# A change to a kernel

A Trainium2 kernel in raw Bass. Each change is traced through the code before it is run; then its result is given, and at the end why.

## The inputs

From the reference program:

~~~python
kernel_name = 'mk_prb_d1_jaxref_r4_178fbd'
_drawn_inputs = setup_inputs
def setup_inputs(seed: int=0):
    np.random.seed(seed)
    _w = jnp.asarray
    def _L0_attn_setup():
        import jax, jax.numpy as jnp
        import numpy as np
        B, T, DM = (4, 512, 256)
        H, DK, DV = (16, 64, 64)
        key = jax.random.key(seed)
        ks = jax.random.split(key, 6)
        s = 0.02
        x = jax.random.normal(ks[0], (B, T, DM), dtype=jnp.float32)
        Wq = jax.random.normal(ks[1], (H, DM, DK), dtype=jnp.float32) * s
        Wk = jax.random.normal(ks[2], (H, DM, DK), dtype=jnp.float32) * s
        Wv = jax.random.normal(ks[3], (H, DM, DV), dtype=jnp.float32) * s
        Wo = jax.random.normal(ks[4], (H * DV, DM), dtype=jnp.float32) * s
        bo = jnp.zeros((DM,), dtype=jnp.float32)
        return {'x': x, 'Wq': Wq, 'Wk': Wk, 'Wv': Wv, 'Wo': Wo, 'bo': bo}
    _L0_attn_in = _L0_attn_setup()
    def _L0_ffn_setup():
        import jax, jax.numpy as jnp
        import numpy as np
        B, S, D = (2, 512, 256)
        I = 128
        E = 16
        TOP_K = 2
        def _mlp(x, wg, wu, wd):
            return jnp.einsum('bsi,id->bsd', jax.nn.silu(x @ wg) * (x @ wu), wd)
        key = jax.random.key(seed)
        ks = jax.random.split(key, 10)
        sc_d = 1.0 / np.sqrt(D)
        sc_i = 1.0 / np.sqrt(I)
        return {'x': jax.random.normal(ks[0], (B, S, D), dtype=jnp.float32), 'gate_w': jax.random.normal(ks[1], (D, E), dtype=jnp.float32) * sc_d, 'gate_b': jnp.zeros((E,), dtype=jnp.float32), 'shared_wg': jax.random.normal(ks[2], (D, I), dtype=jnp.float32) * sc_d, 'shared_wu': jax.random.normal(ks[3], (D, I), dtype=jnp.float32) * sc_d, 'shared_wd': jax.random.normal(ks[4], (I, D), dtype=jnp.float32) * sc_i, 'experts_wg': jax.random.normal(ks[5], (E, D, I), dtype=jnp.float32) * sc_d, 'experts_wu': jax.random.normal(ks[6], (E, D, I), dtype=jnp.float32) * sc_d, 'experts_wd': jax.random.normal(ks[7], (E, I, D), dtype=jnp.float32) * sc_i}
    _L0_ffn_in = _L0_ffn_setup()
    _d = {'L0_attn_x': _L0_attn_in['x'], 'L0_attn_Wq': _L0_attn_in['Wq'], 'L0_attn_Wk': _L0_attn_in['Wk'], 'L0_attn_Wv': _L0_attn_in['Wv'], 'L0_attn_Wo': _L0_attn_in['Wo'], 'L0_attn_bo': _L0_attn_in['bo'], 'L0_ffn_gate_w': _L0_ffn_in['gate_w'], 'L0_ffn_gate_b': _L0_ffn_in['gate_b'], 'L0_ffn_shared_wg': _L0_ffn_in['shared_wg'], 'L0_ffn_shared_wu': _L0_ffn_in['shared_wu'], 'L0_ffn_shared_wd': _L0_ffn_in['shared_wd'], 'L0_ffn_experts_wg': _L0_ffn_in['experts_wg'], 'L0_ffn_experts_wu': _L0_ffn_in['experts_wu'], 'L0_ffn_experts_wd': _L0_ffn_in['experts_wd']}
    _x0 = _d['L0_attn_x']
    _d['L0_attn_x'] = jax.random.normal(jax.random.fold_in(jax.random.key(seed), 1), (16, 512, 256), dtype=_x0.dtype)
    del _x0
    return _d
def setup_inputs(seed=0):
    import zlib
    import numpy as np
    out = dict(_drawn_inputs(seed))
    spreads = {'L0_attn_bo': (0.0, 0.379), 'L0_ffn_gate_b': (0.0, 0.1)}
    factors = {'L0_attn_Wq': 8.0, 'L0_attn_Wk': 8.0, 'L0_attn_Wv': 5.061, 'L0_attn_Wo': 5.084}
    for name, (base, spread) in spreads.items():
        noise = np.random.default_rng([zlib.crc32(name.encode()), seed]).standard_normal(out[name].shape)
        drawn = base * np.exp(spread * noise) if base else spread * noise
        out[name] = jnp.asarray(drawn.astype(out[name].dtype))
    for name, factor in factors.items():
        out[name] = (out[name] * factor).astype(out[name].dtype)
    return out
~~~

## The kernel

This version passes the check below. Parts that the changes do not touch are left out, as marked.

~~~python
from contextlib import ExitStack
import numpy as np
import concourse.bass as bass
from concourse import mybir
F32 = mybir.dt.float32
F32R = mybir.dt.float32r
BF16 = mybir.dt.bfloat16
I32 = mybir.dt.int32
ALU = mybir.AluOpType
ACT = mybir.ActivationFunctionType
AX = mybir.AxisListType
P = 128
B, T, D = 16, 512, 256
H, DK = 16, 64
E, FF = 16, 128
KD = D // P
QT = T // P
NTOK = B * T
TT = NTOK // P
PAIRS = H // 2
HALVES = 2
HI, LO = 0, 1
SCALE = DK ** -0.5
EPS = 1e-5
MASKED = 1e30
SLOT_TILE = 256
# ... lines 27 to 29 left out
WPART = KD * FF
WROW = 3 * WPART
# ... lines 32 to 35 left out
FLEX_AT = 229344 - 32 * 1024
# ... lines 37 to 41 left out
DOWN_COLS = slice(2 * WPART, 3 * WPART)
def stage_a(nc, ins, dram, keep):
    with ExitStack() as ctx:
        def sb(name, shape, dt=F32):
            return ctx.enter_context(nc.sbuf_tensor("a_" + name, shape, dt))
        def pb(name, shape, dt=F32):
# ... lines 48 to 54 stand in the diff
        for r in range(DEEP):
            at = nc.sbuf_base
            xn.append(sb(f"xn{r}", [P, QT, D]))
            turned.append(nc.alloc_sbuf_tensor_at(f"a_turned{r}", [P, QT, D], F32R, offset=at))
        xt = [sb(f"xt{r}", [P, KD, T]) for r in range(2)]
        stats = [sb(f"stats{r}", [P, QT, 6]) for r in range(2)]
        mean_var = [sb(f"mean_var{r}", [P, QT, 2]) for r in range(2)]
        std = [sb(f"std{r}", [P, QT]) for r in range(2)]
        rstd = [sb(f"rstd{r}", [P, QT]) for r in range(2)]
# ... lines 64 to 83 stand in the diff
        wv_src = ins["L0_attn_Wv"].rearrange("h (k p) d -> k p h d", p=P)
        wo_src = ins["L0_attn_Wo"].rearrange("(j p) n -> p j n", p=P)
        wqk, wv, wo, shared = keep["wqk"], keep["wv"], keep["wo"], keep["shared"]
        probs = keep["gates"]
        def stage_view(n):
            return staged[:, n * H * DK:(n + 1) * H * DK].rearrange("p (h d) -> p h d", h=H)
        loads = []
        for src, which in ((wq_src, 0), (wk_src, 1)):
            for k in range(KD):
                loads.append((src[k], stage_view(len(loads)),
                              [wqk[:, :, which, hl, k, :].rearrange("p j (h d) -> p j h d", h=2) for hl in range(2)]))
# ... lines 95 to 102 stand in the diff
            @block.sync
            def _(sp):
                def load_x(b):
                    if b >= DEEP:
                        sp.wait_ge(xn_done, b - DEEP + 1)
                    sp.dma_start(x_in[b % DEEP][:, :, :], x_src[b]).then_inc(x_loaded[b % DEEP], DMA)
                def store(b):
                    sp.wait_ge(xn_done, b + 1)
                    sp.dma_start(dram["xn"][b], xn[b % DEEP][:, :, :]).then_inc(xn_stored[b % DEEP], DMA)
# ... lines 112 to 118 left out
                for b in range(B):
                    store(b)
                    if b < len(loads):
                        sp.dma_start(loads[b][1], loads[b][0]).then_inc(stage_loaded[b], DMA)
                    if b + DEEP < B:
                        load_x(b + DEEP)
                    if b == len(loads):
                        for n, name in enumerate(("wg", "wu", "wd")):
# ... lines 127 to 130 left out
                            sp.dma_start(to, src).then_inc(stage_loaded[len(loads)], DMA)
                for r in range(DEEP):
                    sp.wait_ge(xn_stored[r], B // DEEP * DMA)
            @block.gpsimd
            def _(pool):
                pool.memset(ident[:, :], 0.0).then_inc(made, 1)
                pool.memset(eps[:, :], EPS).then_inc(made, 1)
                pool.memset(keep["mask"][:, :], 0.0).then_inc(made, 1)
                pool.wait_ge(made, 3)
                pool.affine_select(out=ident[:, :], in_=ident[:, :], compare_op=ALU.not_equal, fill=1.0, base=0,
# ... lines 141 to 153 stand in the diff
                    act.wait_ge(mean_done, b + 1)
                    act.activation(std[b % 2][:, :], mean_var[b % 2][:, :, 1], ACT.Sqrt, bias=eps[:, 0:1]
                                   ).then_inc(std_done, 1)
                def take_xt(b):
                    for k in range(KD):
                        act.wait_ge(xt_ready, b * KD + k + 1)
                        if b >= 2:
                            act.wait_ge(lg_ready, b - 1)
                        act.activation(xt[b % 2][:, k, :], xt_ps[b % 2][:, k, :], ACT.Copy).then_inc(xt_out, 1)
# ... lines 163 to 172 stand in the diff
                for b in range(B):
# ... lines 174 to 186 stand in the diff
                    dve.wait_ge(x_loaded[b % DEEP], (b // DEEP + 1) * DMA)
                    if b >= 2:
                        dve.wait_ge(std_done, b - 1)
                    for q in range(QT):
                        last = dve.bn_stats(stats[b % 2][:, q, :], x_in[b % DEEP][:, q, :])
                    last.then_inc(stats_done, 1)
                    dve.wait_ge(stats_done, b + 1)
                    for q in range(QT):
                        last = dve.bn_aggr(mean_var[b % 2][:, q, :], stats[b % 2][:, q, :])
                    last.then_inc(mean_done, 1)
                def normalise(b):
                    dve.wait_ge(std_done, b + 1)
                    dve.reciprocal(rstd[b % 2][:, :], std[b % 2][:, :]).then_inc(rstd_done, 1)
                    if b >= DEEP:
                        dve.wait_ge(xn_stored[b % DEEP], b // DEEP * DMA)
                        dve.wait_ge(xt_ready, (b - DEEP + 1) * KD)
                    dve.wait_ge(rstd_done, b + 1)
                    for q in range(QT):
                        last = dve.tensor_scalar(xn[b % DEEP][:, q, :], x_in[b % DEEP][:, q, :], mean_var[b % 2][:, q, 0:1],
                                                 rstd[b % 2][:, q:q + 1], ALU.subtract, ALU.mult)
                    last.then_inc(xn_done, 1)
# ... lines 208 to 224 stand in the diff
                def transposes(b):
# ... lines 226 to 231 stand in the diff
                                                turned[b % DEEP][:, q, k * P:(k + 1) * P], keep["ident_r"][:, :])
                        last.then_inc(xt_ready, 1)
# ... lines 234 to 252 stand in the diff
            return ctx.enter_context(nc.sbuf_tensor("d_" + name, shape, dt))
        def sem(name):
# ... lines 255 to 266 stand in the diff
        bias = sb("bias", [P, QT, 2])
        total = {31: sb("total31", [P, 4]), 20: sb("total20", [P, 4])}
        inverse = {31: sb("inverse31", [P, 4]), 20: sb("inverse20", [P, 4])}
        base = [sb(f"base{r}", [P, QT, D]) for r in range(2)]
        normal = sb("normal", [P, QT, D], F32R)
# ... lines 272 to 277 left out
        xt = flex("xt", [P, HALVES, KD, SLOT_TILE], F32R, 0)
# ... lines 279 to 285 left out
        gates = keep["gates"]
# ... lines 287 to 296 left out
        before = flex("before", [P, P], BF16, 116)
# ... lines 298 to 302 left out
        small = {name: nc.alloc_sbuf_tensor_at("d_" + name, [P, E], I32 if name.endswith("_i") else F32,
                                               offset=FLEX_AT + 125 * 256 + 64 * n)
                 for n, name in enumerate(("rank_i", "rank_of_e", "padded_i", "padded", "ends", "offset", "row_i", "row"))}
        assert nc.sbuf_base <= FLEX_AT, nc.sbuf_base
# ... lines 307 to 312 stand in the diff
        base_loaded = [sem(f"base_loaded{r}") for r in range(2)]
        normal_loaded, bo_loaded = sem("normal_loaded"), sem("bo_loaded")
# ... lines 315 to 344 left out
        UNITS = B * PAIRS
        STEPS = range(-3, UNITS + 4)
        NTH = {(3, 0): 0, (3, 1): 1, (1, 0): 2, (1, 1): 3, (2, 0): 4, (2, 1): 5, (0, 0): 6, (0, 1): 7}
        FILL = {3: 0, 1: 1, 20: 2}
        PARTS = {3: ((3, 0),), 1: ((1, 0),), 20: ((2, 0), (0, 3))}
# ... lines 350 to 353 left out
        FIRST_TICK = FIRST_SCATTER + 2 * B + 5
        TICKS, at = {}, [(u, part) for u in range(FIRST_TICK, UNITS) for part in range(2) ]
# ... lines 356 to 358 left out
        LATE = B - 2
        ITEMS, waiting = [], [(b, q) for b in range(LATE) for q in range(QT)]
        for u in range(LAST_TICK + 2, UNITS + 4):
            due = [(b, u - (b * PAIRS - 2)) for b in range(LATE, B) if 0 <= u - (b * PAIRS - 2) < QT]
            ITEMS += [(u, *item) for item in due]
            for _ in range(2 - len(due)):
                if waiting and u >= waiting[0][0] * PAIRS + 12:
                    ITEMS.append((u, *waiting.pop(0)))
        ITEM = {(b, q): m for m, (_, b, q) in enumerate(ITEMS)}
        def half(r):
            return slice(r * DK, (r + 1) * DK)
        def there(kind, u):
            if kind in ("s3", "s1", "s20"):
                return 0 <= u + 1 < UNITS
            if kind in ("k", "q", "v"):
                return 0 <= u + 2 < UNITS
# ... lines 375 to 381 stand in the diff
        def tick(u, part):
            n = TICKS.get((u, part))
            if n is None:
                return {}
            return {kind: n - back for kind, back in (("dn", 2), ("gu", 1), ("xt", 0)) if 0 <= n - back < SLOT_TILES}
# ... lines 387 to 396 left out
        def emptied(kind, r, u):
            if kind[0] == "t":
                return t_out[r], 3 * u + FILL[int(kind[1:])] + 1
            if kind in ("s3", "s1", "s20"):
                last = {"s3": 3, "s1": 1, "s20": 0}[kind]
                return s_out, 8 * (u + 1) + NTH[last, r] + 1
# ... lines 403 to 409 stand in the diff
        banks, held, taken = {}, [None] * 8, 0
        for u in STEPS:
            for kind, r, t in order(u):
                at = taken % 8
                banks[kind, r, t] = at, held[at] and emptied(*held[at])
# ... lines 415 to 418 left out
        with nc.Block() as block:
            @block.sync
            def _(sp):
# ... lines 422 to 428 left out
                def load_base(b, part):
                    two = slice(part * 2, part * 2 + 2)
# ... lines 431 to 437 stand in the diff
                def clear(n):
                    rows_of = P * ZERO_COLS // D
# ... lines 440 to 447 left out
                def load_pack(e, n):
                    if e == 0 and n == 0:
                        sp.wait_ge(experts_known, 1)
                    if e >= 3 and n == 0:
                        sp.wait_ge(pack_stored[e % 3], e // 3 * HALVES * DMA)
# ... lines 453 to 461 left out
                def load_slots(t):
                    if t == 0:
                        for r in range(2):
                            sp.wait_ge(queued[r], B * QT * DMA)
# ... lines 466 to 550 left out
                for r in range(2):
                    sp.wait_ge(stored[r], B // 2 * 2 * DMA)
            @block.tensor
            def _(pe):
                def take(kind, u, r=0):
                    at, free = banks[kind, r, u]
                    if free is not None:
                        pe.wait_ge(*free)
# ... lines 559 to 565 stand in the diff
                            last = pe.matmul(to[:, :], wqk[:, n % PAIRS, "qk".index(kind), wa, k, :],
                                             xnt[n // PAIRS % 2][:, xb, k, :], start=first,
                                             stop=(k == KD - 1 and (wa, xb) == PASSES[-1]))
                            first = False
                    last.then_inc(p_ready, 1)
                def project_v(u):
                    to, n = take("v", u), (u + 2) // 2
                    b, cols = n // 4, slice(n % 4 * 2 * P, (n % 4 + 1) * 2 * P)
                    for t in range(2):
                        tok = u % 2 * 2 + t
                        for k in range(KD):
                            for xa, wb in PASSES:
                                last = pe.matmul(to[:, t * 2 * P:(t + 1) * 2 * P], xnt[b % 2][:, xa, k, tok * P:(tok + 1) * P],
                                                 wv[:, wb, k, cols], start=(k == 0 and (xa, wb) == PASSES[0]),
                                                 stop=(k == KD - 1 and (xa, wb) == PASSES[-1]))
                    last.then_inc(v_ready, 1)
                def transposes(fill, u):
# ... lines 583 to 585 left out
                    for i, at in PARTS[fill]:
                        for h in range(2):
                            for j in range(i + 1):
                                for r in range(2):
                                    off = (h * slots + at + j) * DK
                                    last = pe.transpose(to[r][:, off:off + DK].bitcast(F32R),
                                                        moved[half(r), i, h, j * P:(j + 1) * P], ident[half(r), half(r)])
                    last.then_inc(t_ready, 1)
                def scores(fill, u):
                    to, r = [take(f"s{fill}", u, h) for h in range(2)], (u + 1) % 2
                    pe.wait_ge(p_out, 2 * (u + 1) + 2)
                    for i, at in PARTS[fill]:
                        cols = (i + 1) * P
                        for n, (qa, kb) in enumerate(PASSES):
                            for h in range(2):
                                last = pe.matmul(to[h][:, at * P:at * P + cols], qs[r][qa][half(h), i * P:(i + 1) * P],
                                                 ks[r][kb][half(h), 0:cols], start=(n == 0), stop=(n == len(PASSES) - 1))
                    last.then_inc(s_ready, 1)
                def weigh(u):
# ... lines 605 to 608 left out
                    for fill, parts in PARTS.items():
                        for i, at in parts:
                            for j in range(i + 1):
                                for h in range(2):
                                    col = u % 2 * P + h * DK
                                    last = pe.matmul(to[half(h), i * P:(i + 1) * P], v[u // 2 % 2][:, j, col:col + DK],
                                                     probs_t[fill][:, h, at + j, :], start=(j == 0), stop=(j == i))
                    last.then_inc(w_ready, 1)
                def project_out(u):
# ... lines 618 to 623 left out
                    for s in range(2):
                        cols = slice((pair * 2 + s) * P, (pair * 2 + s + 1) * P)
                        for j in range(GROUP):
                            for n, (oa, wb) in enumerate(PASSES):
                                last = pe.matmul(to[:, s * D:(s + 1) * D], out_t[g % 2][oa][:, j, cols],
                                                 wo[:, wb, g % 4 * GROUP + j, :], start=(j == 0 and n == 0),
                                                 stop=(j == GROUP - 1 and n == len(PASSES) - 1 and not adds))
                        if adds:
                            for n, (ha, wb) in enumerate(PASSES):
                                last = pe.matmul(to[:, s * D:(s + 1) * D], hs[:, ha, cols], shared[:, wb, DOWN_COLS],
                                                 start=False, stop=(n == len(PASSES) - 1))
                    last.then_inc(o_ready, 1)
                def expand(kind, u):
                    to, b = take(kind, u), u // PAIRS
                    n = 0
                    for k in range(KD):
                        for wa, xb in PASSES:
                            n += 1
                            last = pe.matmul(to[:, :], shared[:, wa, (gate_cols if kind == "gate" else up_cols)(k)],
# ... lines 643 to 649 stand in the diff
                        for q in range(QT):
                            last = pe.transpose(to[:, q * P:(q + 1) * P].bitcast(F32R), normal[:, q, k * P:(k + 1) * P],
                                                ident[:, :])
                        last.then_inc(n_ready, 1)
                def count(kind, u):
                    flat = both[:, :, :].rearrange("p t e -> p (t e)")
                    pe.wait_ge(both_ready, 1)
                    for n in range(2):
                        last = pe.matmul(take(f"{kind}{n}", u)[:, :], (ones_b if kind == "sum" else before)[:, :],
                                         flat[:, n * T:(n + 1) * T], start=True, stop=True)
                    last.then_inc(sums_ready if kind == "sum" else ranks_ready, 1)
                def slot_down(t):
                    to = take("dn", t)
                    pe.wait_ge(slot_done, t + 1)
                    for s in range(SUB):
                        for n, (ha, wb) in enumerate(PASSES):
                            last = pe.matmul(to[:, s * D:(s + 1) * D], slot_hs[:, ha, s * P:(s + 1) * P],
                                             w[t % 3][:, wb, DOWN_COLS], start=(n == 0), stop=(n == len(PASSES) - 1))
                    last.then_inc(y_ready, 1)
                def slot_expand(t):
# ... lines 670 to 672 left out
                    for part, cols in enumerate((gate_cols, up_cols)):
                        n = 0
                        for k in range(KD):
                            for wa, xb in PASSES:
                                n += 1
                                last = pe.matmul(to[:, part * SLOT_TILE:(part + 1) * SLOT_TILE], w[t % 3][:, wa, cols(k)],
# ... lines 679 to 731 left out
            def _(act):
                def take_probs(fill, u):
                    act.wait_ge(t_ready, 3 * u + FILL[fill] + 1)
                    slots = probs_t[fill].shape[2]
                    act.activation(probs_t[fill][:, :, :, half(0)], bank(f"t{fill}", u)[:, 0:2 * slots * DK].rearrange(
                        "p (h j n) -> p h j n", h=2, n=DK), ACT.Copy).then_inc(t_out[0], 1)
                def exponential(i, h, n):
                    at, which = NTH[i, h], 31 if i in (3, 1) else 20
                    act.wait_ge(s_out, 8 * n + at + 1)
                    part = probs[:, i, h, 0:(i + 1) * P]
                    act.activation(part, part, ACT.Exp, bias=bias[:, i, h:h + 1], scale=-1.0,
                                   accum_out=total[which][:, at % 4:at % 4 + 1]).then_inc(exp_done, 1)
# ... lines 744 to 753 left out
                def split_out(u):
                    g = u // GROUP
                    act.wait_ge(w_ready, u + 1)
                    act.activation(out_t[g % 2][HI][:, u % GROUP, :], bank("w", u)[:, :], ACT.Copy).then_inc(w_hi, 1)
                def gate(u):
                    act.wait_ge(gate_ready, u // PAIRS + 1)
                    if u // PAIRS:
# ... lines 761 to 769 stand in the diff
                    act.activation(hs[:, HI, :], hid[:, :], ACT.Copy).then_inc(hs_hi, 1)
                def split_pack(e):
                    act.wait_ge(pack_loaded[e % 3], (e // 3 + 1) * 3 * DMA)
                    act.activation(w[e % 3][:, HI, :], raw[e % 3][:, :], ACT.Copy).then_inc(pack_hi, 1)
# ... lines 774 to 779 left out
                def slot_gate(t):
# ... lines 781 to 783 left out
                    act.activation(slot_hid[:, :], bank("gu", t)[:, 0:SLOT_TILE], ACT.Tanh, scale=0.5).then_inc(slot_tanh, 1)
                def split_xt(t):
                    act.wait_ge(xt_ready, t + 1)
                    act.activation(xt[:, HI, :, :].rearrange("p k n -> p (k n)"), bank("xt", t)[:, :], ACT.Copy
                                   ).then_inc(xt_hi, 1)
# ... lines 789 to 794 stand in the diff
                        split_out(u - 1)
                    if attends:
# ... lines 797 to 843 left out
            def _(dve):
# ... lines 845 to 885 left out
                def gate(u):
                    dve.wait_ge(tanh_done, u // PAIRS + 1)
                    dve.scalar_tensor_tensor(hid[:, :], hid[:, :], 1.0, bank("gate", u)[:, :], ALU.add, ALU.mult
                                             ).then_inc(gated_done, 1)
                def widen(u):
                    dve.wait_ge(up_ready, u // PAIRS + 1)
                    dve.wait_ge(gated_done, u // PAIRS + 1)
# ... lines 893 to 901 stand in the diff
                def then(instruction):
                    steps[0] += 1
                    instruction.then_inc(route_step, 1)
                    dve.wait_ge(route_step, steps[0])
                by_e = lambda value: value[:, :, None].broadcast_to([P, TT, E])
                flat = lambda value: value[:, :, :].rearrange("p t e -> p (t e)")
                rank_of_e, padded, padded_i, ends, offset = (small[n] for n in ("rank_of_e", "padded", "padded_i", "ends",
# ... lines 909 to 920 left out
                def spot_of(n):
                    then(dve.tensor_tensor(work[:, :, :], chosen[n][:, :, :], spots[:, :, :], ALU.mult))
                def slot_of(n):
                    then(dve.tensor_reduce(mark[:, :], work[:, :, :], AX.X, ALU.add))
                    then(dve.tensor_copy(keep["slot"][n][:, :], mark[:, :]))
# ... lines 926 to 931 stand in the diff
                    elif (u, late) in ((0, 1), (2, 1)):
                        n = u // 2
                        then(dve.tensor_reduce(best[n][:, :], gates[:, :, :], AX.X, ALU.max))
# ... lines 935 to 948 left out
                    elif (u, late) == (SUMS_AT, 1):
                        dve.wait_ge(sums_ready, 1)
                        for n in range(2):
                            dve.tensor_copy(flat(tile_sum)[:, n * T:(n + 1) * T], bank(f"sum{n}", u)[:, :]).then_inc(sums_out, 1)
# ... lines 953 to 1000 left out
                def slot_gate(t):
                    dve.wait_ge(slot_tanh, t + 1)
                    dve.scalar_tensor_tensor(slot_hid[:, :], slot_hid[:, :], 1.0, bank("gu", t)[:, 0:SLOT_TILE], ALU.add,
                                             ALU.mult).then_inc(slot_gated, 1)
                def slot_widen(t):
                    dve.wait_ge(slot_gated, t + 1)
                    dve.scalar_tensor_tensor(slot_hid[:, :], slot_hid[:, :], 0.5, bank("gu", t)[:, SLOT_TILE:2 * SLOT_TILE],
                                             ALU.mult, ALU.mult).then_inc(slot_hidden, 1)
                def split_xt(t):
                    dve.wait_ge(xt_hi, t + 1)
                    dve.tensor_tensor(xt[:, LO, :, :].rearrange("p k n -> p (k n)"), bank("xt", t)[:, :],
                                      xt[:, HI, :, :].bitcast(F32).rearrange("p k n -> p (k n)"), ALU.subtract
                                      ).then_inc(xt_done, 1)
# ... lines 1014 to 1017 left out
                def add_routed(m, n):
                    _, b, q = ITEMS[m]
# ... lines 1020 to 1025 left out
                            dve.wait_ge(base_made, b * QT + q + 1)
                    else:
                        dve.wait_ge(first_added, m + 1)
# ... lines 1029 to 1034 stand in the diff
                    if attends:
                        take_probs(3, u)
                        take_probs(1, u)
# ... lines 1038 to 1093 left out
            def _(pool):
# ... lines 1095 to 1116 left out
                def gather_weights(t):
                    if t == 0:
                        for r in range(3):
                            pool.wait_ge(pack_stored[r], (E - r + 2) // 3 * HALVES * DMA)
                    if t >= 3:
                        pool.wait_ge(y_ready, t - 2)
                    pool.indirect_dma_start(
# ... lines 1124 to 1126 left out
                        bounds_check=E * P - 1, oob_is_err=False).then_inc(weights_loaded[t % 3], DMA)
                def gather_rows(m):
                    _, b, q = ITEMS[m]
                    if m == 0:
                        for r in range(2):
                            pool.wait_ge(queued[r], B * QT * DMA)
# ... lines 1133 to 1135 left out
                    for n in range(2):
                        col = b * QT + q
                        pool.indirect_dma_start(
                            out=rows[m % 4 // 2][:, m % 2 * 2 + n, :], out_offset=None, in_=dram["routed"][:, :],
                            in_offset=bass.IndirectOffsetOnAxis(ap=keep["slot"][n][:, col:col + 1], axis=0),
                            bounds_check=SLOTS - 1, oob_is_err=False).then_inc(gathered[m % 4], DMA)
                def normalise(i, h, n):
                    at, which = NTH[i, h], 31 if i in (3, 1) else 20
                    pool.wait_ge(inverse_done, 2 * n + 1 + at // 4)
# ... lines 1145 to 1150 stand in the diff
                pool.memset(before[:, :], 1.0).then_inc(made, 1)
                pool.iota(small["rank_i"][:, :], pattern=[[-1, E]], base=E, channel_multiplier=0).then_inc(made, 1)
                pool.iota(tile_i[:, :], pattern=[[SLOT_TILE, SLOT_TILES]], base=0, channel_multiplier=0).then_inc(made, 1)
# ... lines 1154 to 1184 left out
def program(nc, ins, out):
    with ExitStack() as ctx:
        def sb(name, shape, dt=F32):
            return ctx.enter_context(nc.sbuf_tensor(name, shape, dt))
        dram = {
            "xn": nc.dram_tensor("xn_rows", [B, P, QT, D], F32).ap(),
# ... lines 1191 to 1195 left out
        keep = {
            "ident_r": sb("ident_r", [P, P], F32R),
            "mask": sb("mask", [P, T]),
            "wqk": sb("wqk_all", [P, PAIRS, 2, HALVES, KD, P], F32R),
            "wv": sb("wv_all", [P, HALVES, KD, H * DK], F32R),
            "wo": sb("wo_all", [P, HALVES, PAIRS, D], F32R),
            "shared": sb("shared_all", [P, HALVES, WROW], F32R),
            "weight": [sb(f"weight{n}", [P, TT]) for n in range(2)],
# ... lines 1204 to 1209 stand in the diff
NAMES = ["L0_attn_x", "L0_attn_Wq", "L0_attn_Wk", "L0_attn_Wv", "L0_attn_Wo", "L0_attn_bo", "L0_ffn_gate_w",
         "L0_ffn_gate_b", "L0_ffn_shared_wg", "L0_ffn_shared_wu", "L0_ffn_shared_wd", "L0_ffn_experts_wg",
         "L0_ffn_experts_wu", "L0_ffn_experts_wd"]
def kernel(**inputs):
# ... lines 1214 to 1217 left out
    for name in NAMES:
        a = np.ascontiguousarray(inputs[name])
        arrays[f"in_{name}"] = a
        ins[name] = nc.dram_tensor(f"in_{name}", a.shape, mybir.dt.from_np(a.dtype), kind="ExternalInput").ap()
# ... lines 1222 to 1225 left out
~~~

## The check

Each version is built for the chip and then run in the instruction-level simulator with its race detector on. The run must end, and the outputs must be finite and agree with the reference within bounds. A version can fail by a data race, a semaphore race, a deadlock, NaN or inf, wrong values, a read of memory that it has not written, or a refusal by the build. The simulator fills memory that was never written with NaN and refuses most reads of bytes that still belong to an earlier tile. The race detector takes semaphore waits and drains, with what follows from them, as order. Queue order serves between TensorE's matmuls and transposes, except in the row-tile case below; on another engine it does not order a compute instruction's write after an earlier compute instruction's read, whatever the distance. It also counts as data races, when nothing orders them, two engines on one PSUM bank and 32-partition quadrant, reads included; two matmuls from different row tiles of one tiling mode into one bank and quadrant; and two Pool instructions in which different Q7 cores both read or both write the same 16 partitions, the cores being counted from each operand's start partition. A wait on an engine's compute instruction covers its earlier compute instructions. Most reads of SBUF or PSUM bytes last written under another tensor's name are refused, padding included.

## Change 1, to the kernel above

~~~diff
--- before.py
+++ after.py
@@ -48,7 +48,7 @@
             return ctx.enter_context(nc.psum_tensor("a_" + name, shape, dt))
         def sem(name):
             return ctx.enter_context(nc.semaphore("a_" + name))
-        DEEP = 4
+        DEEP = 5
         ident = sb("ident", [P, P])
         x_in = [sb(f"x_in{r}", [P, QT, D]) for r in range(DEEP)]
         xn, turned = [], []
@@ -64,20 +64,26 @@
         gate_b = sb("gate_b", [P, E])
         gate_w = sb("gate_w", [P, KD, E])
         eps = sb("eps", [P, 1])
-        staged = sb("staged", [P, 8192])
-        shared_in = sb("shared_in", [P, WROW])
+        staged = sb("staged", [P, 6 * H * DK])
+        wo_in, shared_in = keep["wo_in"], keep["shared_in"]
+        al, al_r = [], []
+        for r in range(2):
+            at = nc.sbuf_base
+            al.append(sb(f"al{r}", [E, T]))
+            al_r.append(nc.alloc_sbuf_tensor_at(f"a_al_r{r}", [E, T], F32R, offset=at))
         xt_ps = [pb(f"xt_ps{r}", [P, KD, T]) for r in range(2)]
-        lg_ps = [pb(f"lg_ps{r}", [P, QT, P]) for r in range(2)]
+        lg_ps = [pb(f"lg_ps{r}", [P, T]) for r in range(2)]
+        lb_ps = [pb(f"lb_ps{r}", [P, QT, P]) for r in range(2)]
         x_loaded = [sem(f"x_loaded{r}") for r in range(DEEP)]
         xn_stored = [sem(f"xn_stored{r}") for r in range(DEEP)]
         const_loaded, made = sem("const_loaded"), sem("made")
         stats_done, mean_done, std_done, rstd_done = sem("stats_done"), sem("mean_done"), sem("std_done"), sem("rstd_done")
         xn_done, xt_ready, xt_out = sem("xn_done"), sem("xt_ready"), sem("xt_out")
-        lg_ready, lg_out = sem("lg_ready"), sem("lg_out")
+        first_hi, first_lo = sem("first_hi"), sem("first_lo")
+        lg_ready, al_done, lb_ready, lg_out = sem("lg_ready"), sem("al_done"), sem("lb_ready"), sem("lg_out")
         stage_loaded = [sem(f"stage_loaded{n}") for n in range(8)]
         stage_hi, stage_used = sem("stage_hi"), sem("stage_used")
-        scaled, shared_hi, shared_split = sem("scaled"), sem("shared_hi"), sem("shared_split")
-        sig_done = sem("sig_done")
+        shared_hi = sem("shared_hi")
         x_src = ins["L0_attn_x"].rearrange("b (q p) d -> b p q d", p=P)
         wq_src = ins["L0_attn_Wq"].rearrange("h (k p) d -> k p h d", p=P)
         wk_src = ins["L0_attn_Wk"].rearrange("h (k p) d -> k p h d", p=P)
@@ -95,8 +101,8 @@
         for k in range(KD):
             loads.append((wv_src[k], stage_view(len(loads)),
                           [wv[:, hl, k, :].rearrange("p (h d) -> p h d", h=H) for hl in range(2)]))
-        loads.append((wo_src, staged[:, 6 * H * DK:6 * H * DK + PAIRS * D].rearrange("p (j n) -> p j n", j=PAIRS),
-                      [wo[:, hl, :, :] for hl in range(2)]))
+        loads.append((wo_src, wo_in[:, :, :], [wo[:, hl, :, :] for hl in range(2)]))
+        HERE = len(loads) - 1
         def staged_like(view, part):
             return view if len(part.shape) == 3 else view.rearrange("p (j h) d -> p j h d", h=2)
         with nc.Block() as block:
@@ -141,13 +147,6 @@
                                    pattern=[[-1, P]], channel_multiplier=1).then_inc(made, 1)
                 pool.affine_select(out=keep["mask"][:, T - P:T], in_=keep["mask"][:, T - P:T], compare_op=ALU.is_ge,
                                    fill=MASKED, base=0, pattern=[[-1, P]], channel_multiplier=1).then_inc(made, 1)
-                for n, (_, view, parts) in enumerate(loads):
-                    pool.wait_ge(stage_hi, n + 1)
-                    pool.tensor_tensor(parts[LO], staged_like(view, parts[HI]), parts[HI].bitcast(F32), ALU.subtract
-                                       ).then_inc(stage_used, 1)
-                pool.wait_ge(shared_hi, 1)
-                pool.tensor_tensor(shared[:, LO, :], shared_in[:, :], shared[:, HI, :].bitcast(F32), ALU.subtract
-                                   ).then_inc(shared_split, 1)
             @block.scalar
             def _(act):
                 def deviation(b):
@@ -163,10 +162,13 @@
                 def split(n):
                     view, parts = loads[n][1:]
                     act.wait_ge(stage_loaded[n], DMA)
-                    if n < KD:
-                        act.activation(view, view, ACT.Copy, scale=-SCALE).then_inc(scaled, 1)
-                        act.wait_ge(scaled, n + 1)
-                    act.activation(parts[HI], staged_like(view, parts[HI]), ACT.Copy).then_inc(stage_hi, 1)
+                    act.activation(parts[HI], staged_like(view, parts[HI]), ACT.Copy, scale=-SCALE if n < KD else 1.0
+                                   ).then_inc(stage_hi, 1)
+                def take_logits(b):
+                    act.wait_ge(lg_ready, b + 1)
+                    if b >= 2:
+                        act.wait_ge(lb_ready, b - 1)
+                    act.activation(al[b % 2][:, :], lg_ps[b % 2][0:E, :], ACT.Copy).then_inc(al_done, 1)
                 act.wait_ge(made, 5)
                 act.activation(keep["ident_r"][:, :], ident[:, :], ACT.Copy).then_inc(made, 1)
                 deviation(0)
@@ -174,13 +176,17 @@
                     if b + 1 < B:
                         deviation(b + 1)
                     take_xt(b)
+                    if b == 0:
+                        for k in range(KD):
+                            act.activation(keep["xnt"][0][:, HI, k, :], xt_ps[0][:, k, :], ACT.Copy).then_inc(first_hi, 1)
+                    else:
+                        take_logits(b - 1)
                     if 2 <= b < 2 + len(loads):
                         split(b - 2)
                     if b == 2 + len(loads):
                         act.wait_ge(stage_loaded[len(loads)], 3 * DMA)
                         act.activation(shared[:, HI, :], shared_in[:, :], ACT.Copy).then_inc(shared_hi, 1)
-                act.wait_ge(lg_out, B)
-                act.activation(probs[:, :, :], probs[:, :, :], ACT.Sigmoid).then_inc(sig_done, 1)
+                take_logits(B - 1)
             @block.vector
             def _(dve):
                 def moments(b):
@@ -208,17 +214,29 @@
                 def take_logits(b):
                     if b == 0:
                         dve.wait_ge(const_loaded, 2 * DMA)
-                    dve.wait_ge(lg_ready, b + 1)
-                    dve.tensor_tensor(probs[:, b * QT:(b + 1) * QT, :], lg_ps[b % 2][:, :, 0:E],
+                    dve.wait_ge(lb_ready, b + 1)
+                    dve.tensor_tensor(probs[:, b * QT:(b + 1) * QT, :], lb_ps[b % 2][:, :, 0:E],
                                       gate_b[:, None, :].broadcast_to([P, QT, E]), ALU.add).then_inc(lg_out, 1)
+                def split(n):
+                    view, parts = loads[n][1:]
+                    dve.wait_ge(stage_hi, n + 1)
+                    dve.scalar_tensor_tensor(parts[LO], staged_like(view, parts[HI]), -SCALE if n < KD else 1.0,
+                                             parts[HI].bitcast(F32), ALU.mult, ALU.subtract).then_inc(stage_used, 1)
                 moments(0)
                 for b in range(B):
                     if b + 1 < B:
                         moments(b + 1)
                     normalise(b)
-                    if b >= 2:
-                        take_logits(b - 2)
-                for b in range(B - 2, B):
+                    if b == 1:
+                        for k in range(KD):
+                            dve.wait_ge(first_hi, k + 1)
+                            dve.tensor_tensor(keep["xnt"][0][:, LO, k, :], xt_ps[0][:, k, :],
+                                              keep["xnt"][0][:, HI, k, :].bitcast(F32), ALU.subtract).then_inc(first_lo, 1)
+                    if b >= 3:
+                        take_logits(b - 3)
+                    if 3 <= b < 3 + HERE:
+                        split(b - 3)
+                for b in range(B - 3, B):
                     take_logits(b)
             @block.tensor
             def _(pe):
@@ -226,6 +244,8 @@
                     pe.wait_ge(xn_done, b + 1)
                     if b >= 2:
                         pe.wait_ge(xt_out, (b - 1) * KD)
+                    if b == 2:
+                        pe.wait_ge(first_lo, KD)
                     for k in range(KD):
                         for q in range(QT):
                             last = pe.transpose(xt_ps[b % 2][:, k, q * P:(q + 1) * P].bitcast(F32R),
@@ -234,19 +254,30 @@
                 def logits(b):
                     pe.wait_ge(xt_out, (b + 1) * KD)
                     if b >= 2:
+                        pe.wait_ge(al_done, b - 1)
+                    for k in range(KD):
+                        last = pe.matmul(lg_ps[b % 2][0:E, :], gate_w[:, k, :], xt[b % 2][:, k, :], start=(k == 0),
+                                         stop=(k == KD - 1))
+                    last.then_inc(lg_ready, 1)
+                def logits_back(b):
+                    pe.wait_ge(al_done, b + 1)
+                    if b >= 2:
                         pe.wait_ge(lg_out, b - 1)
                     for q in range(QT):
-                        for k in range(KD):
-                            last = pe.matmul(lg_ps[b % 2][:, q, 0:E], xt[b % 2][:, k, q * P:(q + 1) * P], gate_w[:, k, :],
-                                             start=(k == 0), stop=(k == KD - 1))
-                    last.then_inc(lg_ready, 1)
+                        last = pe.transpose(lb_ps[b % 2][:, q, 0:E].bitcast(F32R), al_r[b % 2][:, q * P:(q + 1) * P],
+                                            keep["ident_r"][0:E, 0:E])
+                    last.then_inc(lb_ready, 1)
                 pe.wait_ge(made, 6)
                 pe.wait_ge(const_loaded, 2 * DMA)
                 for b in range(B):
                     transposes(b)
                     if b:
                         logits(b - 1)
+                    if b >= 2:
+                        logits_back(b - 2)
                 logits(B - 1)
+                for b in range(B - 2, B):
+                    logits_back(b)
 def stream(nc, ins, dram, keep, out):
     with ExitStack() as ctx:
         def sb(name, shape, dt=F32):
@@ -255,12 +286,11 @@
             return ctx.enter_context(nc.semaphore("d_" + name))
         ident, mask = keep["ident_r"], keep["mask"]
         wqk, wv, wo, shared = keep["wqk"], keep["wv"], keep["wo"], keep["shared"]
-        xnt = [sb(f"xnt{r}", [P, HALVES, KD, T], F32R) for r in range(2)]
+        xnt = keep["xnt"]
         ks = [[sb(f"ks{r}{hl}", [P, T], F32R) for hl in range(HALVES)] for r in range(2)]
         qs = [[sb(f"qs{r}{hl}", [P, T], F32R) for hl in range(HALVES)] for r in range(2)]
         v = [sb(f"v{r}", [P, QT, 2 * P]) for r in range(2)]
-        probs_at = nc.sbuf_base
-        probs = sb("probs", [P, QT, 2, T])
+        probs, probs_at = keep["probs"], keep["probs_at"]
         moved = nc.alloc_sbuf_tensor_at("d_probs_moved", [P, QT, 2, T], F32R, offset=probs_at)
         probs_t = {3: sb("probs_t3", [P, 2, 4, P]), 1: sb("probs_t1", [P, 2, 2, P]), 20: sb("probs_t20", [P, 2, 4, P])}
         out_t = [[sb(f"out_t{r}{hl}", [P, GROUP, T], F32R) for hl in range(HALVES)] for r in range(2)]
@@ -307,6 +337,7 @@
         ring = [ctx.enter_context(nc.psum_tensor(f"d_bank{n}", [P, T], F32)) for n in range(8)]
         n_ready, n_hi, n_out = sem("n_ready"), sem("n_hi"), sem("n_out")
         zeroed, zero_stored = sem("zeroed"), sem("zero_stored")
+        sig_done, late_split = sem("sig_done"), sem("late_split")
         made, both_ready, route_step = sem("made"), sem("both_ready"), sem("route_step")
         slots_known, experts_known = sem("slots_known"), sem("experts_known")
         sums_ready, sums_out, ranks_ready, ranks_out = sem("sums_ready"), sem("sums_out"), sem("ranks_ready"), sem("ranks_out")
@@ -375,7 +406,7 @@
             if kind in ("gate", "up"):
                 return 0 <= u < UNITS and u % PAIRS == 1
             if kind in ("n0", "n1"):
-                return (u + 5) % PAIRS == 0 and 0 <= (u + 5) // PAIRS < B if u > 0 else u == -3
+                return (u + 5) % PAIRS == 0 and 0 < (u + 5) // PAIRS < B
             if kind in ("sum0", "sum1", "rank0", "rank1"):
                 return u == (SUMS_AT if kind[0] == "s" else RANKS_AT)
             return 2 <= u < UNITS + 2 if kind == "o" else 0 <= u < UNITS
@@ -403,7 +434,7 @@
             if kind in ("k", "q"):
                 return p_out, 2 * (u + 2) + "kq".index(kind) + 1
             return {"v": (v_out[u % 2], (u + 2) // 2 + 1), "o": (o_out, u - 1), "w": (w_out, u + 1),
-                    "n0": (n_out, 2 * ((u + 5) // PAIRS) + 1), "n1": (n_out, 2 * ((u + 5) // PAIRS) + 2),
+                    "n0": (n_out, 2 * ((u + 5) // PAIRS) - 1), "n1": (n_out, 2 * ((u + 5) // PAIRS)),
                     "sum0": (sums_out, 1), "sum1": (sums_out, 2), "rank0": (ranks_out, 1), "rank1": (ranks_out, 2),
                     "gate": (gated_done, u // PAIRS + 1), "up": (hidden_done, u // PAIRS + 1), "xt": (xt_done, u + 1),
                     "gu": (slot_hidden, u + 1), "dn": (y_done, u + 1)}[kind]
@@ -431,7 +462,8 @@
                     sp.dma_start(base[b % 2][:, two, :], x_src[b, :, two, :]).then_inc(base_loaded[b % 2], DMA)
                 def load_normal(b, part):
                     if b and part == 0:
-                        sp.wait_ge(n_ready, b * 2)
+                        if b > 1:
+                            sp.wait_ge(n_ready, (b - 1) * KD)
                         sp.wait_ge(x_summed, b * QT)
                     two = slice(part * 2, part * 2 + 2)
                     sp.dma_start(normal[:, two, :].bitcast(F32), dram["xn"][b, :, two, :]).then_inc(normal_loaded, DMA)
@@ -559,7 +591,8 @@
                     return ring[at]
                 def project(kind, u):
                     to, n = take(kind, u), u + 2
-                    pe.wait_ge(n_out, (n // PAIRS + 1) * KD)
+                    if n >= PAIRS:
+                        pe.wait_ge(n_out, n // PAIRS * KD)
                     first = True
                     for k in range(KD):
                         for wa, xb in PASSES:
@@ -643,7 +676,7 @@
                                              xnt[b % 2][:, xb, k, :], start=(n == 1), stop=(n == KD * len(PASSES)))
                     last.then_inc(gate_ready if kind == "gate" else up_ready, 1)
                 def turn(u):
-                    b = (u + 5) // PAIRS if u > 0 else 0
+                    b = (u + 5) // PAIRS
                     pe.wait_ge(normal_loaded, (b + 1) * 2 * DMA)
                     for k in range(KD):
                         to = take(f"n{k}", u)
@@ -761,9 +794,9 @@
                         act.wait_ge(hs_done, u // PAIRS)
                     act.activation(hid[:, :], bank("gate", u)[:, :], ACT.Tanh, scale=0.5).then_inc(tanh_done, 1)
                 def split_normal(u):
-                    b = (u + 5) // PAIRS if u > 0 else 0
+                    b = (u + 5) // PAIRS
                     for k in range(KD):
-                        act.wait_ge(n_ready, b * KD + k + 1)
+                        act.wait_ge(n_ready, (b - 1) * KD + k + 1)
                         act.activation(xnt[b % 2][:, HI, k, :], bank(f"n{k}", u)[:, :], ACT.Copy).then_inc(n_hi, 1)
                 def split_hidden(u):
                     act.wait_ge(hidden_done, u // PAIRS + 1)
@@ -789,6 +822,7 @@
                 def split_slots(t):
                     act.wait_ge(slot_hidden, t + 1)
                     act.activation(slot_hs[:, HI, :], slot_hid[:, :], ACT.Copy).then_inc(slot_hi, 1)
+                act.activation(keep["gates"][:, :, :], keep["gates"][:, :, :], ACT.Sigmoid).then_inc(sig_done, 1)
                 for u in STEPS:
                     attends, ahead = 0 <= u < UNITS, there("s3", u)
                     if 0 <= u - 1 < UNITS:
@@ -893,9 +927,9 @@
                     dve.scalar_tensor_tensor(hid[:, :], hid[:, :], 0.5, bank("up", u)[:, :], ALU.mult, ALU.mult
                                              ).then_inc(hidden_done, 1)
                 def split_normal(u):
-                    b = (u + 5) // PAIRS if u > 0 else 0
+                    b = (u + 5) // PAIRS
                     for k in range(KD):
-                        dve.wait_ge(n_hi, b * KD + k + 1)
+                        dve.wait_ge(n_hi, (b - 1) * KD + k + 1)
                         dve.tensor_tensor(xnt[b % 2][:, LO, k, :], bank(f"n{k}", u)[:, :], xnt[b % 2][:, HI, k, :].bitcast(F32),
                                           ALU.subtract).then_inc(n_out, 1)
                 steps = [0]
@@ -926,6 +960,7 @@
                 def route(u, late):
                     if (u, late) == (0, 0):
                         dve.wait_ge(made, 8)
+                        dve.wait_ge(sig_done, 1)
                         then(dve.tensor_copy(rank_of_e[:, :], small["rank_i"][:, :]))
                         then(dve.tensor_copy(tile_start[:, :], tile_i[:, :]))
                         then(dve.tensor_copy(small["row"][:, 0:1], small["row_i"][:, 0:1]))
@@ -1029,6 +1064,8 @@
                     dve.scalar_tensor_tensor(to, rows[m % 4 // 2][:, m % 2 * 2 + n, :], keep["weight"][n][:, col:col + 1], to,
                                              ALU.mult, ALU.add).then_inc(routed_added if n else first_added, 1)
                 for u in STEPS:
+                    if u == -1:
+                        dve.wait_ge(late_split, 2)
                     attends, ahead = 0 <= u < UNITS, there("s3", u)
                     if 0 <= u - 1 < UNITS:
                         split_out(u - 1)
@@ -1145,6 +1182,10 @@
                     part = probs[:, i, h, 0:(i + 1) * P]
                     pool.tensor_scalar(part, part, inverse[which][:, at % 4:at % 4 + 1], 1.0, ALU.mult, ALU.mult
                                        ).then_inc(norm_done, 1)
+                pool.tensor_tensor(wo[:, LO, :, :], keep["wo_in"][:, :, :], wo[:, HI, :, :].bitcast(F32), ALU.subtract
+                                   ).then_inc(late_split, 1)
+                pool.tensor_tensor(shared[:, LO, :], keep["shared_in"][:, :], shared[:, HI, :].bitcast(F32), ALU.subtract
+                                   ).then_inc(late_split, 1)
                 pool.memset(zeros[:, :], 0.0).then_inc(zeroed, 1)
                 pool.memset(ones[:, :], 1.0).then_inc(made, 1)
                 pool.memset(ones_b[:, :], 1.0).then_inc(made, 1)
@@ -1204,6 +1245,11 @@
             "slot": [sb(f"slot{n}", [P, TT], I32) for n in range(2)],
             "weight_row": sb("weight_row", [P, SLOT_TILES], I32),
         }
+        keep["xnt"] = [sb(f"d_xnt{r}", [P, HALVES, KD, T], F32R) for r in range(2)]
+        keep["probs_at"] = nc.sbuf_base
+        keep["probs"] = sb("d_probs", [P, QT, 2, T])
+        keep["wo_in"] = nc.alloc_sbuf_tensor_at("wo_in", [P, PAIRS, D], F32, offset=keep["probs_at"])
+        keep["shared_in"] = nc.alloc_sbuf_tensor_at("shared_in", [P, WROW], F32, offset=keep["probs_at"] + PAIRS * D * 4)
         keep["gates"] = nc.alloc_sbuf_tensor_at("gates", [P, TT, E], F32, offset=FLEX_AT)
         stage_a(nc, ins, dram, keep)
         stream(nc, ins, dram, keep, out)
~~~

### Trace

1. The hunks in order.
- `DEEP` goes from 4 to 5: the rings `x_in`, `xn`, `turned`, `x_loaded`, `xn_stored`.
- `staged` shrinks to 6144 columns. `wo_in` and `shared_in` move to `keep`. New: `al`/`al_r`, `lb_ps`, `first_hi`, `first_lo`, `al_done`, `lb_ready`.
- The wo load goes to `wo_in`; `HERE = 6`.
- Pool's LO splits leave stage A. ACT folds the scale into its copy and gains `take_logits`. The sigmoid moves to `stream`.
- DVE gains `split` and the batch-0 `xnt` LO part; its `take_logits` lags by three.
- PE makes logits as [E, T] and transposes them back.
- `stream`: `xnt` and `probs` come from `keep`; `n0`/`n1` begin at batch 1 with shifted counts; `sig_done` and `late_split` are new; Pool makes two late LO splits.
- `program`: the `keep` allocations.

2. Space. `keep`: 512 + 2048 + 32768 + 16384 + 16384 + 6144 + 1024, a few hundred bytes for `weight_row`, then `xnt` 16384 and `probs` 16384: about 108350. Stage A: ident 512, `x_in` 20480, `xn` 20480, `xt` 8192, small ones 516, `staged` 24576, `al` 4096: 78852. The total is near 187200 and `FLEX_AT` is 196576, so over 9 KB is spare. `wo_in` (8192) plus `shared_in` (3072) is 11264, inside `probs` (16384). PSUM: `xt_ps` 4 banks, `lg_ps` 2, `lb_ps` 2: exactly 8.

3. Does the logits chain order itself? `logits(b)` writes `lg_ps[b % 2][0:E, :]`, one bank of 512 fp32, after `al_done >= b - 1`, so copy b-2 has left it. ACT's `take_logits(b)` waits `lg_ready >= b + 1` and `lb_ready >= b - 1`, so `al[b % 2]` has been read by transpose b-2. `logits_back(b)` waits `al_done >= b + 1` and `lg_out >= b - 1`. DVE waits `lb_ready >= b + 1`. At b = 0, 2 and 15 these close. `xt` is overwritten only after `lg_ready >= b - 1`, that is logits b-2. The transpose has input [16, 128], identity [16, 16], output [128, 16], all F32R as in `transposes`. `al_r` shares address and shape with `al`, the same form as `turned` over `xn`.

4. Can the chain stall? DVE at b = 3 waits in `take_logits(0)` for `lb_ready` 1. PE gives it at b = 2 after `transposes(2)`, `logits(1)` and `logits_back(0)`. `transposes(2)` needs `xn_done` 3 (DVE already past `normalise(2)`) and `first_lo` 2 (DVE at b = 1). `first_lo` needs `first_hi`, which ACT gives at b = 0 after `take_xt(0)`. `split(0)` on DVE at b = 3 needs `stage_hi` 1, from ACT at b = 2 after `take_logits(1)`, which needs `lg_ready` 2 from PE at b = 2. No cycle. At the end DVE takes 13 to 15 while PE runs `logits_back(14)` and `(15)` after `logits(15)`, and ACT closes with `take_logits(15)`.

5. Do ACT and DVE meet on a bank of `xt_ps[0]`? DVE reads slice k after `first_hi >= k + 1`; ACT's remaining read is slice 1, another bank. `transposes(2)` waits for `first_lo`. Closed.

6. Ring of five, first trips. `load_x(5)` waits `xn_done >= 1`, so slot 0 has been normalised. `normalise(5)` waits `xn_stored[0] >= DMA` and `xt_ready >= 2`, so store 0 and transpose 0 are past. Middle: `normalise(10)` waits `xn_stored[0] >= 2 * DMA`. Last: `normalise(15)` waits `xn_stored[0] >= 3 * DMA`, then `store(15)` waits `xn_done >= 16` and raises `xn_stored[0]` towards `4 * DMA`.

7. Is store 15 waited for? The only closing wait is the untouched `sp.wait_ge(xn_stored[r], B // DEEP * DMA)`. With DEEP 4 it was 16 // 4 = 4 stores per slot, exact. With DEEP 5 it is 16 // 5 = 3. Slots 1 to 4 hold three stores each (slot 1: 1, 6, 11). Slot 0 holds four: 0, 5, 10, 15. The wait on slot 0 asks for 48 of 64, and step 6 shows that 48 had been reached before store 15 was even issued. Nothing printed waits for 64.

8. Does anything else order it? The Trainium skill's DMA page says that the ordering an author has is the completion semaphore, and that queue or engine placement is no substitute. The end of the block can gather engines, but no printed line makes it wait for a DMA in flight. `stream` uses other semaphores.

9. What do the later accesses touch? Store 15 reads `xn0` in SBUF, at offset 512 + 5 * 4096 = 20992 to 25088 past the end of `keep`. `stream` allocates from the same base: `ks` 0 to 8192, `qs` to 16384, `v0` to 20480, `v1` to 24576, `probs_t3` to 28672. So `v1` and `probs_t3` lie on `xn0`, whose bytes that DMA reads. In DRAM, `load_normal` for b = 15 reads `dram["xn"][15]`, which store 15 writes. Both are unordered pairs on every schedule, whatever the simulated distance. In time the store would very likely have finished, so values would be right; the detector goes by order.

10. Batch shift in `stream`. Batch b now adds 2 to `n_ready` and `n_out` from b = 1. `project` waits `n // PAIRS * KD`: batch 1 needs 2, exact. `emptied` gives 2b - 1 and 2b, exact. `load_normal(2, 0)` waits `n_ready >= 2`, batch 1 turned; `load_normal(1, 0)` relies on `x_summed >= QT`, the only reader left for batch 0. Batch 0's `xnt[0]` is full from `first_hi` and `first_lo`.

11. Late splits. `wo_in` and `shared_in` are loaded under those names and read by Pool before DVE passes `dve.wait_ge(late_split, 2)` at u = -1, where the first score fill `there("s3", -1)` can first write `probs`. PE's uses of the LO halves come after scores that passed through DVE. The sigmoid on `gates` precedes `route(0, 0)` by `sig_done`. The remaining lines of `gates` readers are left out.

12. Weighing. The logits chain, the batch shift, the space and the late splits close. The fault is the stale closing count: the sixteenth xn store is left in flight at the end of stage A. It likely makes a data race on `xn0`'s bytes with `v1`/`probs_t3`, and on `xn_rows[15]` in DRAM. A semaphore race on a reused `xn_stored0` is possible but depends on how freed semaphores are handled, which is not printed. Forecast: a data race.

Verdict before the run: it fails with a data race (chance of passing: 12 in 100).

### Result

The version failed with a data race.

~~~text
RaceCondition: Single-core race (core 0)
WRITE(a_staged) without proper synchronization with prior op WRITE(gates_51) which is DVE instruction #93, but this WRITE is only synchronized with DVE instructions through #92. The current op is SDMA packets on HWDGE queue of SP (qSPDynamicHW) engines 0,1,2,3,4,5,6,7,8,9,10,11,12,13,14,15 (#23 on engine 0).
Prior Instruction I-477 : DVE TensorTensor wait:S[a_lb_ready]>=3 out=[dt.float32@gates_51_set+128:[[1024, 128], [1, 64]]] in=[dt.float32@a_lb_ps0_set:[[512, 128], [128, 4], [1, 16]], dt.float32@a_gate_b_set:[[16, 128], [0, 4], [1, 16]]] op=AluOpType.add  update:S[a_lg_out]++1
Current Instruction I-96 :  SP DMACopy out=[dt.float32@a_staged_set+5120:[[6144, 128], [64, 16], [1, 64]]] in=[dt.float32@in_L0_attn_Wv_set+8192:[[64, 128], [16384, 16], [1, 64]]] queue=qSPDynamicHW mode=Copy oob_is_err=True cce_op=AluOpType.bypass single_packet=False ant_dge_precooked=True  update:S[a_stage_loaded5]+=16
~~~

## Trying a fix

Load 5 writes staged columns 5120 to 6143 while DVE's third `take_logits` writes `gates` elements 128 to 191, bytes 197088 to 197343 from `FLEX_AT` 196576. No wait separates them because they should not overlap. Step 2 ends stage A near 187200 and this slice near 183100, counting from zero. The overlap implies a higher base, likely the 16 KiB descriptor scratch on the Trainium skill's SBUF page: the slice becomes about 195400 to 199500 and the total about 203600. `al0` then meets `gates` too. `DEEP = 5`, `al` and the earlier `keep` allocations set it off. A repair needs about 7 KB; `gates` takes only 4096 bytes of the 32 KiB flex area, so the 24576 bytes of `staged` fit behind it and the deeper rings stay. Step 7's short closing wait is mended too.

~~~diff
--- before.py
+++ after.py
@@ -65,5 +65,5 @@
         gate_w = sb("gate_w", [P, KD, E])
         eps = sb("eps", [P, 1])
-        staged = sb("staged", [P, 6 * H * DK])
+        staged = nc.alloc_sbuf_tensor_at("a_staged", [P, 6 * H * DK], F32, offset=FLEX_AT + TT * E * 4)
         wo_in, shared_in = keep["wo_in"], keep["shared_in"]
         al, al_r = [], []
@@ -137,5 +137,5 @@
                             sp.dma_start(to, src).then_inc(stage_loaded[len(loads)], DMA)
                 for r in range(DEEP):
-                    sp.wait_ge(xn_stored[r], B // DEEP * DMA)
+                    sp.wait_ge(xn_stored[r], (B - r + DEEP - 1) // DEEP * DMA)
             @block.gpsimd
             def _(pool):
~~~

`staged` now occupies 200672 to 225248, below 229344, and the ordinary allocations end near 179000, so neither `staged` nor `al` touches `gates`. The closing waits ask for four stores on slot 0 and three on each other slot, exactly what is issued. The flex tensors of `stream` now reuse bytes of `staged`, with the block boundary between. Left-out users of the flex area and the shifted batch counts carry the remaining risk; a pass is likely. Chance of passing: 77 in 100.

The patched version was refused by the build.

~~~text
AssertionError: SBUF tensor a_al_r0_58 offset=175108 not aligned to 32
  line 1269, in kernel: program(nc, ins, out)
  line 1254, in program: stage_a(nc, ins, dram, keep)
  line 73, in stage_a: al_r.append(nc.alloc_sbuf_tensor_at(f"a_al_r{r}", [E, T], F32R, offset=at))
~~~

### A second try, on top of the first

The first try's patch fell short at build time, so the `gates` overlap and the closing wait are not yet tested. The new message puts `al_r0` at 175108, which leaves 4 when divided by 32. That is `nc.sbuf_base` right after the 4-byte `eps`. Before the patch `staged` was allocated between them: its start was rounded up and its 24576 bytes end aligned, so `at` was aligned. With `staged` in the flex area that rounding now happens only when `al0` is allocated, after `at` was read, so `at` names neither an aligned address nor the start of `al0`. The view has to take the address that `al` really got. Reading the base after the allocation and subtracting `4 * T`, its 2048 bytes per partition, gives that under any rounding of the start. `xn` and `probs_at` follow tensors whose sizes are multiples of 32.

~~~diff
--- before.py
+++ after.py
@@ -69,6 +69,6 @@
         al, al_r = [], []
         for r in range(2):
-            at = nc.sbuf_base
             al.append(sb(f"al{r}", [E, T]))
+            at = nc.sbuf_base - 4 * T
             al_r.append(nc.alloc_sbuf_tensor_at(f"a_al_r{r}", [E, T], F32R, offset=at))
         xt_ps = [pb(f"xt_ps{r}", [P, KD, T]) for r in range(2)]
~~~

`al0` starts at the first aligned address after 175108 and `al1` follows, so both `al_r` views share their tensors' bytes and end near 179250, far below `gates` at 196576. `staged` at 200672 is a multiple of 32 and ends at 225248. The first try's two patches therefore get their run. What remains is a fault hidden by the two refusals, in the left-out flex users or the late splits, so a pass is likely but not sure. Chance of passing: 78 in 100.

The patched version passed the check.

The run confirms the three patched lines together: `staged` behind `gates`, the closing count and the `al_r` offset. The refusal shows that the `al_r` offset was needed once `staged` had moved. The count was never tested apart from the move, so it is not proven needed, and nothing was run on a chip. The first try names `al` among what set the overlap off, but `al` is allocated after `staged` and did not move the reported slice; it only added its own overlap with `gates`. The patch cures the overlap with `DEEP = 5` kept, adding order only in the closing wait. It gives up no part of the change, only free flex bytes during stage A. That left-out flex users tolerate this was a guess until the run.

## Why change 1 failed

A tensor placed by hand reserves nothing: the running allocation can grow into it, and stage A has no assert such as `stream`'s `assert nc.sbuf_base <= FLEX_AT`. The rule follows from the code's fixed offset and the first message. Before the change stage A ended near 170 KB, so room protected it. A chip is harmed: Wv overwrites the logits of batches 0 and 1 already stored in `gates`.

The trace in hindsight. The forecast outcome, a data race, was reached by a wrong cause: steps 7 to 9 blamed the closing store count.

Step 2 decided it and is false: "over 9 KB is spare". The tensor sum is right, but it is not the end address. The build message gives 175108 after `eps`, where step 2's sizes give about 158530; the difference is the 16384 bytes of scratch that most likely lie below, and some rounding. With `staged` and `al` the failing version ends near 203800, about 7200 past `FLEX_AT`. Step 12's claim that "the space" closes is false likewise, and its "The fault is the stale closing count" does not name the fault that the message reports.

The closing count recounts correctly: 16 // 5 = 3 against four stores in slot 0. Whether the block's end covers the fourth is not printed, and no run tested the short count once the overlap was gone, so step 9's "Both are unordered pairs on every schedule" is unsupported. Step 11's PE ordering rests partly on left-out lines; the patched version keeps those lines and passed.

To carry over. When a change grows running SBUF allocations beneath a tensor placed at a fixed offset, start the byte sum at the allocator's real base, DMA scratch included, and compare the end with that offset.
